# A change to a kernel

A Trainium2 kernel in raw Bass. Each change is traced through the code before it is run; then its result is given, and at the end why.

## The inputs

From the reference program:

~~~python
kernel_name = 'mk_decoder_preln_d2_seqx_r8_a92c1d'
~~~

The reference program's inputs, by name, type and shape:

~~~text
x: float32 [8, 256, 128]
ctx_2048: float32 [8, 256, 256]
mask_BxS2_fk1: float32 [8, 256]
mask_BxS2_ik0: int32 [8, 256]
L0_attn_Wq: float32 [128, 64]
L0_attn_Wk: float32 [128, 64]
L0_attn_Wv: float32 [128, 128]
L0_attn_Wg: float32 [128, 128]
L0_attn_Wgk1: float32 [128, 16]
L0_attn_Wgk2: float32 [16, 64]
L0_attn_bgk2: float32 [64]
L0_attn_norm_w: float32 [16]
L0_attn_Wo: float32 [128, 128]
L0_xattn_W_src: float32 [256, 256]
L0_xattn_b_src: float32 [256]
L0_xattn_W_tgt: float32 [128, 128]
L0_xattn_b_tgt: float32 [128]
L0_xattn_W_out: float32 [128, 256]
L0_xattn_b_out: float32 [128]
L0_ffn_router_w: float32 [128, 8]
L0_ffn_router_b: float32 [8]
L0_ffn_w1: float32 [8, 128, 1024]
L0_ffn_w2: float32 [8, 512, 128]
L1_attn_W_DQ: float32 [128, 32]
L1_attn_W_UQ: float32 [32, 128]
L1_attn_W_QR: float32 [32, 64]
L1_attn_W_DKV: float32 [128, 32]
L1_attn_W_UK: float32 [32, 128]
L1_attn_W_UV: float32 [32, 128]
L1_attn_W_KR: float32 [128, 4]
L1_attn_W_O: float32 [128, 128]
L1_xattn_b: float32 [1]
L1_ffn_w_gate: float32 [128, 8]
L1_ffn_b_gate: float32 [8]
L1_ffn_W1: float32 [8, 128, 512]
L1_ffn_b1: float32 [8, 512]
L1_ffn_W2: float32 [8, 512, 128]
L1_ffn_b2: float32 [8, 128]
~~~

## The kernel

This version passes the check below. Parts that the changes do not touch are left out, as marked.

~~~python
import numpy as np
import concourse.bass as bass
from concourse import mybir
from contextlib import ExitStack
FP32 = mybir.dt.float32
BF16 = mybir.dt.bfloat16
I32 = mybir.dt.int32
U32 = mybir.dt.uint32
ALU = mybir.AluOpType
ACT = mybir.ActivationFunctionType
AX = mybir.AxisListType
B, T, D, DC = 8, 256, 128, 256
P = 128
TILES = B * T // P
QT = 4
QN = QT * P
QUADS = TILES // QT
QB = QN // T
CHUNK = 64
GH, DK, DV = 8, 8, 16
XH, XD = 8, 16
STRIP = 32
XG = XH // 4
Q_PARTS = (0, 0, 0, None, 1, 1, 2)
K_PARTS = (0, 1, 2, None, 0, 1, 0)
SLOT_ROWS = len(Q_PARTS) * XD
ROW_BIAS = 3 * XD
ROW_MAX = ROW_BIAS + 1
MH, MD, MR, ML = 16, 8, 4, 32
MG = MH // 4
EXP, F = 8, 512
SLOTS = 24
EPS = 1e-5
BIG = 1e30
CLIP = 80.0
X_COLS, M_COLS = D + XH, D + MH
CONST_PLAN = [("ident", 128), ("chunk_mask", 128), ("tri", 128), ("ones", 128), ("head_mask", 8),
# ... lines 38 to 41 left out
WEIGHT_PLAN = [("wq", 128), ("wk", 128), ("wv", 128), ("wg", 128), ("wgk1", 16), ("wgk2", 128), ("bgk", 1),
# ... lines 43 to 47 left out
def columns(plan):
    at, out = 0, {}
    for name, n in plan:
        out[name] = (at, n)
        at += n
    return out, at
CC, CN = columns(CONST_PLAN)
WC, WN = columns(WEIGHT_PLAN)
def build(nc, A):
    ctx = ExitStack()
    with ctx:
        def sb(name, shape, dt=FP32):
            return ctx.enter_context(nc.sbuf_tensor(name, shape, dt))
        sems = {}
        def S(name):
            if name not in sems:
                sems[name] = ctx.enter_context(nc.semaphore(name))
            return sems[name]
        cst = sb("cst", [P, CN])
        wts = sb("wts", [P, WN])
        def C(name, rows=P, r0=0):
            a, n = CC[name]
            return cst[r0:r0 + rows, a:a + n]
        def W(name, rows=P, r0=0):
            a, n = WC[name]
            return wts[r0:r0 + rows, a:a + n]
# ... lines 74 to 95 left out
        oT = sb("oT", [P, QN])
        ctxT = sb("ctxT", [P, 2, QN])
        mask_row = sb("mask_row", [P, B * T])
        mask_bias = sb("mask_bias", [1, B * T], BF16)
# ... lines 100 to 102 left out
        mask_i = mask_row[:, :].bitcast(I32)
        qa = sb("qa", [P, MG, QN])
        ka = sb("ka", [P, MG, QN])
        vm = sb("vm", [P, QT, MH, STRIP])
        vx = vm[:, :, 0:XH, :]
# ... lines 108 to 111 left out
        sel_kp = sb("sel_kp", [P, 3, XH, P], BF16)
        q_parts = sb("q_parts", [P, 3, QN], BF16)
        k_parts = sb("k_parts", [P, 3, QN], BF16)
        qs, ks0 = (t[:, :, :].rearrange("p g t -> p (g t)").bitcast(BF16).rearrange("p (h t) -> p h t", h=XH)
                   for t in (qa, ka))
        neg_max = sb("neg_max", [P, QT, XH])
        nm_rest = sb("nm_rest", [P, QT, XH])
        nm_parts = sb("nm_parts", [P, QT, 3, XH], BF16)
        nm_rows = sb("nm_rows", [3 * XH, QN], BF16)
        lr, absz, negz, cum = (
            pT[0:rows, c // 2, c % 2 * QN:(c % 2 + 1) * QN] for c, rows in enumerate((16, P, P, P)))
        eb, enb, ke, kd = (qa[:, g, :] for g in range(MG))
        lat, tq, xo0, xo1 = (t[:, :, :].rearrange("p a b -> p (a b)") for t in (gate, vg, o_sb, o_sq))
# ... lines 125 to 144 left out
        pos = sb("pos", [P, TILES], U32)
        slot_ge = sb("slot_ge", [P, SLOTS, EXP])
        slot_f = sb("slot_f", [P, SLOTS])
        slot_e = sb("slot_e", [P, SLOTS], I32)
        zeros = sb("zeros", [P, D])
        w1 = sb("w1", [P, EXP * 2 * F])
        w2 = sb("w2", [P, EXP * 4 * D])
        ks1 = w2[:, 4 * QN:8 * QN].bitcast(BF16).rearrange("p (h t) -> p h t", h=XH)
        ks = (ks0, ks1)
        w1b, w2b = w1[:, 0:EXP * F], w1[:, EXP * F:2 * EXP * F]
        hidT = pT[:, 0, :].rearrange("p (s f) -> p s f", s=2)
        xs, xsT, ys = (pT[:, 1, k * 256:(k + 1) * 256].rearrange("p (s d) -> p s d", s=2) for k in range(3))
        act_a = am[:, 0, :, :].rearrange("p h i -> p (h i)").rearrange("p (s f) -> p s f", s=2)
        hid = am[:, 1, :, :].rearrange("p h i -> p (h i)").rearrange("p (s f) -> p s f", s=2)
        ps = ctx.enter_context(nc.psum_tensor("ps", [P, 8, 512], FP32))
        def bank(b, rows=P, r0=0):
            return ps[r0:r0 + rows, b, :]
        ident = C("ident")
        block = ctx.enter_context(nc.Block())
        def tri3(ap, k):
            return ap.rearrange("p (a b) -> p a b", a=k)
        def dve_wait(v, sem, value):
            v.wait_ge(sem, value)
            v.memset(unused[0:1, 0:1], 0.0)
        def dve_ln(v, n):
            for j in range(QT):
                v.bn_stats(stats[:, j, :], xq[:, j, :]).then_inc(S("ln_stats"), 1)
            dve_wait(v, S("ln_stats"), (n + 1) * QT)
            for j in range(QT):
                i = v.bn_aggr(mv[:, j, :], stats[:, j, :])
            i.then_inc(S("ln_mv"), 1)
            v.wait_ge(S("ln_rstd"), n + 1)
            v.wait_ge(S("ln_mv"), n + 1)
            for j in range(QT):
                v.tensor_scalar(xn[:, j, :], xq[:, j, :], mv[:, j, 0:1], rstd[:, j:j + 1],
                                ALU.subtract, ALU.mult).then_inc(S("ln_xn"), 1)
        def pool_ln(g, n):
            g.wait_ge(S("ln_mv"), n + 1)
            g.tensor_tensor(ve[:, :], mv[:, :, 1], C("eps")[:, 0:QT], ALU.add).then_inc(S("ln_ve"), 1)
            g.wait_ge(S("ln_ve"), n + 1)
            g.tensor_tensor(rstd[:, :], ve[:, :], C("neg_half")[:, 0:QT], ALU.pow).then_inc(S("ln_rstd"), 1)
        def pe_ln(pe, n, b):
            for j in range(QT):
                pe.wait_ge(S("ln_xn"), n * QT + j + 1)
                i = pe.transpose(bank(b)[:, j * P:(j + 1) * P], xn[:, j, :], ident)
            i.then_inc(S("ln_xnT_ps"), 1)
        def act_ln(a, n, b):
            a.wait_ge(S("ln_xnT_ps"), n + 1)
            a.activation(xnT[:, :], bank(b), ACT.Copy).then_inc(S("ln_xnT"), 1)
# ... lines 194 to 209 left out
            def scores(j):
                pe.wait_ge(S("qe_bd"), n * QT + j + 1)
                if j == 3:
                    pe.wait_ge(S("kdn"), n + 1)
                pe.matmul(bank(j), ke_bd[:, j, :], qe_bd[:, j % 2, :, :], start=True, stop=True)\
                  .then_inc(S("sc_ps"), 1)
            def outputs(j):
                b, t = j // 2, j % 2
                pe.wait_ge(S("am"), 2 * (n * QT + j + 1))
                if j == 2:
                    pe.wait_ge(S("silu"), n + 1)
                for h in range(GH):
                    i = pe.matmul(bank(5 + b, STRIP, STRIP * (h % 4))[:, h // 4 * T + t * P:h // 4 * T + (t + 1) * P],
                                  vx[:, j, h, :], am[:, j % 2, h, :], start=True, stop=True, skip_group_check=True)
                i.then_inc(S("o_ps"), 1)
# ... lines 225 to 270 left out
        def chunks(ap, odd):
            return ap.rearrange("p (j c t) -> p j c t", c=2, t=CHUNK)[:, :, odd, :]
# ... lines 273 to 308 left out
        def dve_gla(v, n):
# ... lines 310 to 327 left out
            eb3 = eb.rearrange("p (c t) -> p c t", t=CHUNK)
            last = eb3[:, :, CHUNK - 1:CHUNK].broadcast_to([P, QN // CHUNK, CHUNK])
            v.tensor_tensor(kd.rearrange("p (c t) -> p c t", t=CHUNK),
                            ke.rearrange("p (c t) -> p c t", t=CHUNK), last, ALU.mult).then_inc(S("kd"), 1)
            def masked(j):
                v.wait_ge(S("sc_ps"), n * QT + j + 1)
                if j >= 2:
                    v.wait_ge(S("o_ps"), n * QT + j - 1)
                for r in (0, CHUNK):
                    v.tensor_tensor(am[r:r + CHUNK, j % 2, :, r:r + CHUNK],
                                    bank(j, CHUNK, r).rearrange("p (h i) -> p h i", h=GH),
                                    C("chunk_mask", CHUNK, r)[:, r:r + CHUNK].unsqueeze(1)
                                    .broadcast_to([CHUNK, GH, CHUNK]), ALU.mult).then_inc(S("am"), 1)
# ... lines 341 to 380 left out
        def pool_gla(g, n):
            g.wait_ge(S("qe"), n + 1)
            for j in range(QT):
                if j >= 2:
                    g.wait_ge(S("sc_ps"), n * QT + j - 1)
                g.tensor_tensor(qe_bd[:, j % 2, :, :],
                                qe[:, j, :].unsqueeze(1).broadcast_to([P, GH, CHUNK]),
                                C("head_mask").unsqueeze(2).broadcast_to([P, GH, CHUNK]), ALU.mult)\
                 .then_inc(S("qe_bd"), 1)
            g.wait_ge(S("silu"), n + 1)
            g4 = gate[:, :, :].rearrange("p a (h d) -> p (a h) d", d=DV)
            g.tensor_tensor(g4, g4, W("norm_w").unsqueeze(1).broadcast_to([P, QT * GH, DV]), ALU.mult)\
             .then_inc(S("gw"), 1)
            for b in range(QB):
                hs = slice(2 * b * GH, 2 * (b + 1) * GH)
                g.wait_ge(S("ss"), QB * n + b + 1)
                g.tensor_tensor(ss[:, hs], ss[:, hs], C("eps")[:, hs], ALU.add).then_inc(S("ss_e"), 1)
                g.wait_ge(S("ss_e"), QB * n + b + 1)
                g.tensor_tensor(rs[:, hs], ss[:, hs], C("neg_half")[:, hs], ALU.pow).then_inc(S("rs"), 1)
        UB = XH // 2
        UX = QB * UB
        def unit(e):
            return e // UB, 2 * (e % UB)
        ORDER = [("M", 0), ("M", 1), ("M", 2), ("M", 3), ("N", 0), ("M", 4), ("M", 5), ("E", 0), ("M", 6),
                 ("E", 1), ("M", 7), ("E", 2), ("N", 1), ("E", 3), ("E", 4), ("E", 5), ("E", 6), ("E", 7)]
        SCORES = [k for k in ORDER if k[0] != "N"]
        def pair(kind, e):
            return 2 * (SCORES.index((kind, e)) % 3)
        PACK_BANKS = {"k": (2, 4, 6, 7, 2, 4, 6, 7), "q": (6, 7, 4, 5, 6, 7, 6, 7)}
        def pe_project(pe, n):
            pe.wait_ge(S("ctx_in"), 16 * (n + 1))
            for half in range(2):
                i = pe.matmul(bank(3), W("x_k")[:, half * P:(half + 1) * P], ctxT[:, half, :],
                              start=(half == 0), stop=(half == 1))
            i.then_inc(S("xk_ps"), 1)
            for j in range(QT):
                o = bank(5)[:, j * P:(j + 1) * P]
                for half in range(2):
                    pe.matmul(o, ctxT[:, half, j * P:(j + 1) * P], W("x_v")[:, half * P:(half + 1) * P],
                              start=(half == 0), stop=False)
                i = pe.matmul(o, C("ones", 1), W("x_vb", 1), start=False, stop=True)
            i.then_inc(S("xv_ps"), 1)
        def pe_pack(pe, side, n, h):
# ... lines 424 to 429 left out
            if side == "q":
                for part, (lo, rows) in enumerate(((0, 64), (64, 32), (96, 16))):
                    i = pe.matmul(bank(banks[h], rows, lo), sel_qp[:, h, lo:lo + rows], q_parts[:, part, :],
                                  start=True, stop=True)
            else:
                for part in range(3):
                    i = pe.matmul(bank(banks[h]), sel_kp[:, part, h, :], k_parts[:, part, :],
                                  start=(part == 0), stop=(part == 2))
            i.then_inc(S(side + "_slots_ps"), 1)
        def pe_keys(pe, n):
            for h in range(XH):
                pe_pack(pe, "k", n, h)
        def pe_xattn(pe, n, layer):
# ... lines 443 to 446 left out
            def before(k):
                at = SCORES.index(k)
                if at == 0:
                    pe.wait_ge(S("mask_row_in"), 16 * (n + 1))
                if at < UB:
                    pe.wait_ge(S("q_slots"), XH * n + 2 * at + 2)
                if at >= 3:
                    kind, e = SCORES[at - 3]
                    pe.wait_ge(S("mx_read" if kind == "M" else "ex_read"), UX * n + e + 1)
            def max_scores(e):
                b, h0 = unit(e)
                before(("M", e))
                for jj in range(2):
                    for qt in range(2):
                        q0 = b * T + qt * P
                        i = pe.matmul(bank(pair("M", e) + jj)[:, qt * T:(qt + 1) * T],
                                      qs[0:SLOT_ROWS, h0 + jj, q0:q0 + P],
                                      kl[0:SLOT_ROWS, h0 + jj, b * T:(b + 1) * T], start=True, stop=True)
                i.then_inc(S("mx_ps"), 1)
            def exp_scores(e):
                b, h0 = unit(e)
                before(("E", e))
                if e % UB == 0:
                    pe.wait_ge(S("max_in"), 48 * (QB * n + b + 1))
                for jj in range(2):
                    for kt in range(2):
                        k0 = b * T + kt * P
                        i = pe.matmul(bank(pair("E", e) + jj)[:, kt * T:(kt + 1) * T],
                                      kl[0:SLOT_ROWS, h0 + jj, k0:k0 + P],
                                      qs[0:SLOT_ROWS, h0 + jj, b * T:(b + 1) * T], start=True, stop=True)
                i.then_inc(S("ex_ps"), 1)
            def max_rows(b):
                pe.wait_ge(S("nm_parts"), QB * n + b + 1)
                for t in range(2):
                    i = pe.matmul(bank(6 + b, 3 * XH)[:, t * P:(t + 1) * P],
                                  nm_parts[:, 2 * b + t, :, :].rearrange("p l h -> p (l h)"), ident_b[:, :],
                                  start=True, stop=True)
                i.then_inc(S("nm_ps"), 1)
            def values(e):
# ... lines 486 to 489 left out
                if e == 0:
                    pe.wait_ge(S("xva"), n + 1)
                for jj in range(2):
                    g, r = (h0 + jj) // 4, STRIP * ((h0 + jj) % 4)
# ... lines 494 to 499 left out
            def to_tokens(b):
                pe.wait_ge(S("xo"), QB * n + b + 1)
                for t in range(2):
                    for g in range(XG):
                        i = pe.matmul(bank(2 + b)[:, t * X_COLS:(t + 1) * X_COLS],
                                      on[b][:, g * T + t * P:g * T + (t + 1) * P],
                                      C("x_sel")[:, g * X_COLS:(g + 1) * X_COLS], start=(g == 0), stop=(g == XG - 1))
                i.then_inc(S("x_tokens"), 1)
# ... lines 508 to 538 left out
        def act_parts(a, side, n, src, scale, ready, count):
            parts = q_parts if side == "q" else k_parts
            a.wait_ge(S(ready), count)
            a.activation(parts[:, 0, :], src, ACT.Copy, scale=scale).then_inc(S(side + "_part0"), 1)
            a.wait_ge(S(side + "_rest"), n + 1)
            a.activation(parts[:, 1, :], rest[side], ACT.Copy).then_inc(S(side + "_part1"), 1)
        def dve_parts(v, side, n, src, scale):
            parts = q_parts if side == "q" else k_parts
            v.wait_ge(S(side + "_part0"), n + 1)
            v.scalar_tensor_tensor(rest[side], src, scale, parts[:, 0, :], ALU.mult, ALU.subtract)\
             .then_inc(S(side + "_rest"), 1)
            v.wait_ge(S(side + "_rest"), n + 1)
            v.wait_ge(S(side + "_part1"), n + 1)
            v.tensor_tensor(parts[:, 2, :], rest[side], parts[:, 1, :], ALU.subtract)\
             .then_inc(S(side + "_part2"), 1)
        def act_slots(a, side, n, layer):
            out, ones = (qs, "q_one") if side == "q" else (ks[layer], "k_ones")
            for h in range(XH):
                a.wait_ge(S(side + "_slots_ps"), XH * n + h + 1)
                a.activation(out[0:SLOT_ROWS, h, :], bank(PACK_BANKS[side][h], SLOT_ROWS), ACT.Identity,
                             bias=C(ones, SLOT_ROWS)).then_inc(S(side + "_slots"), 1)
        def act_key_part(a, part, n, q, layer):
            if part == 1:
                a.wait_ge(S("k_rest"), n + 1)
                a.activation(k_parts[:, 1, :], rest["k"], ACT.Copy).then_inc(S("k_part1"), 1)
                return
            if layer == 0:
                a.wait_ge(S("kf"), n + 1)
            else:
                a.wait_ge(S("k_in"), 16 * (q + 1))
            a.activation(k_parts[:, 0, :], kf if layer == 0 else ctxT[:, 0, :], ACT.Copy)\
             .then_inc(S("k_part0"), 1)
        def dve_keys(v, n, q):
            v.wait_ge(S("xk_ps"), n + 1)
            v.scalar_tensor_tensor(kf, bank(3), W("x_kb"), mask_row[:, bass.ds(q * QN, QN)], ALU.add, ALU.mult)\
             .then_inc(S("kf"), 1)
        def dve_key_parts(v, n, q):
            dve_parts(v, "k", n, kf, 1.0)
            v.wait_ge(S("xv_ps"), n + 1)
            m = mask_col[:, bass.ds(q * QT, QT)].unsqueeze(2).unsqueeze(3).broadcast_to([P, QT, XH, XD])
            v.tensor_tensor(xv[0][:, :, :, 0:XD], bank(5).rearrange("p (a h d) -> p a h d", a=QT, h=XH), m,
                            ALU.mult).then_inc(S("xva"), 1)
        def pool_key_parts(g, n, q):
            g.wait_ge(S("k_part0"), n + 1)
            g.tensor_tensor(rest["k"], ctxT[:, 0, :], k_parts[:, 0, :], ALU.subtract).then_inc(S("k_rest"), 1)
            g.wait_ge(S("k_rest"), n + 1)
            g.wait_ge(S("k_part1"), n + 1)
            g.tensor_tensor(k_parts[:, 2, :], rest["k"], k_parts[:, 1, :], ALU.subtract)\
             .then_inc(S("k_part2"), 1)
        def act_xattn(a, n, q, layer):
            MX = QB * MH // 2
            act_parts(a, "q", n, qf, float(XD) ** -0.5, "qf", n + 1)
            act_slots(a, "q", n, layer)
            if layer == 1:
                a.wait_ge(S("v_in"), 16 * (q + 1))
                a.wait_ge(S("mpv"), MX * (q + 1))
                a.activation(vx[:, :, :, 0:XD], ctxT[:, 1, :].rearrange("p (a h d) -> p a h d", a=QT, h=XH),
                             ACT.Copy).then_inc(S("xva"), 1)
            def copy_values(b):
                a.wait_ge(S("pv"), UX * n + UB * (b + 1))
                a.activation(on[b], bank(6 + b), ACT.Copy).then_inc(S("xo"), 1)
# ... lines 600 to 622 left out
        def dve_xattn(v, n, q, layer):
            cols = bass.ds(q * QN, QN)
            if layer == 0:
                v.wait_ge(S("xq_ps"), n + 1)
                v.scalar_tensor_tensor(qf, bank(1), W("x_qb"), mask_row[:, cols], ALU.add, ALU.mult)\
                 .then_inc(S("qf"), 1)
            else:
                v.wait_ge(S("ln_xnT"), 3 * n + 2)
                hb = has[:, bass.ds(q * QB, QB)].unsqueeze(2).broadcast_to([P, QB, T])
                v.tensor_tensor(tri3(qf, QB), tri3(xnT[:, :], QB), hb, ALU.mult).then_inc(S("qf"), 1)
            v.wait_ge(S("qf"), n + 1)
            dve_parts(v, "q", n, qf, float(XD) ** -0.5)
            STEPS = 4 + layer
            def minus_max(b):
                step = [layer * 4 * QB * QUADS + STEPS * (QB * q + b)]
                def done(i):
                    step[0] += 1
                    i.then_inc(S("nm_step"), 1)
                    v.wait_ge(S("nm_step"), step[0])
# ... lines 642 to 671 left out
            for b in range(QB):
                xb = xq[:, 2 * b:2 * b + 2, :]
                if layer == 0:
                    v.wait_ge(S("xout_ps"), QB * n + b + 1)
                    v.tensor_tensor(xb, xb, bank(b)[:, 0:T].rearrange("p (a d) -> p a d", a=2), ALU.add)\
                     .then_inc(S("x2"), 1)
                else:
                    v.wait_ge(S("xon"), QB * n + b + 1)
                    v.tensor_tensor(xb, xb, gate[:, 2 * b:2 * b + 2, :], ALU.add).then_inc(S("x2"), 1)
            v.wait_ge(S("x2"), QB * (n + 1))
        def sp_xattn(sp, n, q, layer):
            sp.wait_ge(S("k_slots"), XH * (n + 1))
            sp.dma_start(ks[layer][ROW_BIAS:ROW_BIAS + 1, :, :],
                         mask_bias[:, bass.ds(q * QN, QN)].unsqueeze(1).broadcast_to([1, XH, QN]))\
              .then_inc(S("mask_row_in"), 16)
            for b in range(QB):
                sp.wait_ge(S("nm_rows"), QB * n + b + 1)
                for part in range(3):
                    sp.dma_start(qs[ROW_MAX + part:ROW_MAX + part + 1, :, b * T:(b + 1) * T],
                                 nm_rows[part * XH:(part + 1) * XH, b * T:(b + 1) * T]).then_inc(S("max_in"), 16)
        MU = MH // 2
        MX = QB * MU
        p_part = [pT[:, c // 2, c % 2 * 512:(c % 2 + 1) * 512] for c in range(4)]
        m_on = [xo0, xo1] + [pT[:, 0, c * 512:(c + 1) * 512] for c in range(2)]
        M_RING = 4
        key_ring = w2[:, 0:M_RING * 2 * T].rearrange("p (u j t) -> p u j t", u=M_RING, j=2)
        def m_head(u, jj):
            hp = u % MU
            return u // MU, hp // 2, STRIP * (2 * (hp % 2) + jj)
        def m_pair(u):
            return 2 * (u % 2)
        def m_bank(b, g):
            return 4 + 2 * b + g // 2
# ... lines 705 to 741 left out
            def values(u):
                b, hp = u // MU, u % MU
                pe.wait_ge(S("mp"), MX * n + u + 1)
                for jj in range(2):
                    r, g = STRIP * (2 * (hp % 2) + jj), hp // 2
                    o = bank(m_bank(b, g), STRIP, r)[:, g % 2 * T:(g % 2 + 1) * T]
                    p = pT[:, u % 3, jj * 512:jj * 512 + 3 * P]
                    pe.matmul(o, vm[:, 2 * b, 2 * hp + jj, :], p[:, 0:T], start=True, stop=False,
                              skip_group_check=True)
                    i = pe.matmul(o[:, P:T], vm[:, 2 * b + 1, 2 * hp + jj, :], p[:, T:T + P], start=False,
                                  stop=True, skip_group_check=True)
                i.then_inc(S("mpv"), 1)
# ... lines 754 to 788 left out
            def copy_values(b):
                a.wait_ge(S("mpv"), MX * n + MU * (b + 1))
                for c in range(2 * b, 2 * b + 2):
                    a.activation(m_on[c], bank(4 + c), ACT.Copy).then_inc(S("mo"), 1)
            def ring(u):
                if u >= M_RING:
                    a.wait_ge(S("ms_ps"), MX * n + u - M_RING + 1)
                for jj in range(2):
                    b, g, r = m_head(u, jj)
                    i = a.activation(key_ring[r:r + STRIP, u % M_RING, jj, :],
                                     ka[r:r + STRIP, g, b * T:(b + 1) * T], ACT.Copy)
                i.then_inc(S("key_ring"), 1)
# ... lines 801 to 819 left out
            def rope(name):
                return C(name).unsqueeze(1).broadcast_to([P, QB, T])
# ... lines 822 to 856 left out
        def pe_router(pe, n, layer):
            pe.wait_ge(S("ln_xnT"), 3 * n + 3)
            for j in range(QT):
                i = pe.matmul(bank(1)[:, j * EXP:(j + 1) * EXP], xnT[:, j * P:(j + 1) * P],
                              W("r%d_w" % layer), start=True, stop=True)
            i.then_inc(S("lg_ps"), 1)
        def dve_router(v, n, q, layer):
            tiles = bass.ds(q * QT, QT)
            v.wait_ge(S("lg_ps"), n + 1)
            v.tensor_tensor(lg[:, tiles, :], bank(1)[:, 0:QT * EXP].rearrange("p (a e) -> p a e", a=QT),
                            W("r%d_b" % layer).unsqueeze(1).broadcast_to([P, QT, EXP]), ALU.add)\
             .then_inc(S("lg"), 1)
            v.tensor_copy(x_all[:, tiles, :], xq[:, :, :]).then_inc(S("x_saved"), 1)
            v.wait_ge(S("xn_saved"), n + 1)
        def act_router(a, n, q):
            a.wait_ge(S("ln_xn"), QT * 3 * (n + 1))
            a.activation(xn_all[:, bass.ds(q * QT, QT), :], xn[:, :, :], ACT.Copy).then_inc(S("xn_saved"), 1)
        def pe_sort(pe, layer):
            pe.wait_ge(S("onehot"), layer + 1)
            oh = onehot[:, :, :].rearrange("p t e -> p (t e)")
            pe.matmul(bank(0)[:, 0:P], C("tri"), oh, start=True, stop=True)
            pe.matmul(bank(1)[:, 0:P], C("ones"), oh, start=True, stop=True).then_inc(S("rank_ps"), 1)
        def act_sort(a, layer):
            a.wait_ge(S("lless"), layer + 1)
            a.activation(lex[:, :, :], lg[:, :, :], ACT.Exp).then_inc(S("lex"), 1)
        SORT_STEPS = 18
        def dve_sort(v, layer):
            step = [layer * SORT_STEPS]
            def done(i):
                step[0] += 1
                i.then_inc(S("sort"), 1)
                v.wait_ge(S("sort"), step[0])
            def over(ap, shape, axis):
                return ap.unsqueeze(axis).broadcast_to(shape)
# ... lines 891 to 923 left out
            if layer == 0:
                v.memset(slot_f[:, :], 0.0).then_inc(S("ys"), 2)
                v.wait_ge(S("ys"), 2)
            se = [P, SLOTS, EXP]
            done(v.tensor_tensor(slot_ge[:, :, :], over(C("slot_iota"), se, 2), over(ends[:, :], se, 1), ALU.is_ge))
            done(v.tensor_reduce(slot_f[:, :], slot_ge[:, :, :], AX.X, ALU.add))
            if layer == 0:
                for s in range(2):
                    v.memset(ys[:, s, :], 0.0).then_inc(S("y_out%d" % s), 16)
            v.tensor_scalar(slot_e[:, :], slot_f[:, :], float(EXP - 1), None, ALU.min).then_inc(S("slots"), 1)
        TURNS = SLOTS // 2
        def pool_scatter(g, layer):
            g.wait_ge(S("pos"), layer + 1)
            g.wait_ge(S("xn_saved"), QUADS * (layer + 1))
            g.wait_ge(S("zeroed"), 16)
            for t in range(TILES):
                g.indirect_dma_start(A["sorted_x"], bass.IndirectOffsetOnAxis(ap=pos[:, t:t + 1], axis=0),
                                     xn_all[:, t, :], None).then_inc(S("scattered"), 16)
        def pool_gather(g, layer):
            for s in range(2):
                g.wait_ge(S("y_out%d" % s), 16 * ((layer + 1) * TURNS + 1))
            for t in range(TILES):
                g.indirect_dma_start(xn_all[:, t, :], None, A["sorted_y"],
                                     bass.IndirectOffsetOnAxis(ap=pos[:, t:t + 1], axis=0))\
                 .then_inc(S("gathered"), 16)
        def sp_experts(sp, layer):
            sp.wait_ge(S("scattered"), 16 * TILES * (layer + 1))
            for s in range(2):
                sp.dma_start(xs[:, s, :], A["sorted_x"][s * P:(s + 1) * P, :]).then_inc(S("xs_in%d" % s), 16)
            with sp.Fori(0, TURNS - 1) as i:
                n = i + layer * TURNS
                for s in range(2):
                    sp.wait_ge(S("xsT_ps"), 2 * n + s + 1)
                    sp.dma_start(xs[:, s, :], A["sorted_x"][bass.ds((i * 2 + 2 + s) * P, P), :])\
                      .then_inc(S("xs_in%d" % s), 16)
                for s in range(2):
                    sp.wait_ge(S("ys"), 2 * n + s + 3)
                    sp.dma_start(A["sorted_y"][bass.ds((i * 2 + s) * P, P), :], ys[:, s, :])\
                      .then_inc(S("y_out%d" % s), 16)
            for s in range(2):
                sp.wait_ge(S("ys"), 2 * TURNS * (layer + 1) + 1 + s)
                sp.dma_start(A["sorted_y"][(SLOTS - 2 + s) * P:(SLOTS - 1 + s) * P, :], ys[:, s, :])\
                  .then_inc(S("y_out%d" % s), 16)
        def pe_experts(pe, layer):
            pe.wait_ge(S("slots"), layer + 1)
            pe.wait_ge(S("w_in"), 32 * (layer + 1))
            with pe.Fori(0, TURNS) as i:
                n = i + layer * TURNS
                es = [pe.value_load(slot_e[0:1, bass.ds(i * 2 + s, 1)], min_val=0, max_val=EXP - 1)
                      for s in range(2)]
                for s in range(2):
                    pe.wait_ge(S("ys"), 2 * n + s + 1)
                    pe.wait_ge(S("xs_in%d" % s), 16 * (n + 1))
                    pe.transpose(bank(4 * s)[:, 0:P], xs[:, s, :], ident).then_inc(S("xsT_ps"), 1)
                for s in range(2):
                    pe.wait_ge(S("xsT"), 2 * n + s + 1)
                    if layer == 0:
                        for half in range(2):
                            k = pe.matmul(bank(4 * s + 1 + half), xsT[:, s, :],
                                          w1[:, bass.ds(es[s] * (2 * F) + half * F, F)], start=True, stop=True)
                    else:
                        k = pe.matmul(bank(4 * s + 1), xsT[:, s, :], w1b[:, bass.ds(es[s] * F, F)],
                                      start=True, stop=True)
                    k.then_inc(S("h_ps"), 1)
                for s in range(2):
                    pe.wait_ge(S("hid"), 2 * n + s + 1)
                    for j in range(4):
                        k = pe.transpose(bank(4 * s + 3)[:, j * P:(j + 1) * P], hid[:, s, j * P:(j + 1) * P], ident)
                    k.then_inc(S("hT_ps"), 1)
                for s in range(2):
                    pe.wait_ge(S("hidT"), 2 * n + s + 1)
                    wsrc = w2 if layer == 0 else w2b
                    for j in range(4):
                        k = pe.matmul(bank(4 * s)[:, 0:D], hidT[:, s, j * P:(j + 1) * P],
                                      wsrc[:, bass.ds(es[s] * (4 * D) + j * D, D)], start=(j == 0), stop=(j == 3))
                    k.then_inc(S("y_ps"), 1)
        def act_experts(a, layer):
            a.wait_ge(S("slots"), layer + 1)
            with a.Fori(0, TURNS) as i:
                n = i + layer * TURNS
                if layer == 1:
                    es = [a.value_load(slot_e[0:1, bass.ds(i * 2 + s, 1)], min_val=0, max_val=EXP - 1)
                          for s in range(2)]
                for s in range(2):
                    a.wait_ge(S("xsT_ps"), 2 * n + s + 1)
                    a.activation(xsT[:, s, :], bank(4 * s)[:, 0:P], ACT.Copy).then_inc(S("xsT"), 1)
                for s in range(2):
                    a.wait_ge(S("h_ps"), 2 * n + s + 1)
                    if layer == 0:
                        a.activation(act_a[:, s, :], bank(4 * s + 1), ACT.Silu).then_inc(S("silu_a"), 1)
                    else:
                        a.activation(hid[:, s, :], bank(4 * s + 1), ACT.Copy).then_inc(S("hid"), 1)
                for s in range(2):
                    a.wait_ge(S("hT_ps"), 2 * n + s + 1)
                    if layer == 0:
                        a.activation(hidT[:, s, :], bank(4 * s + 3), ACT.Copy).then_inc(S("hidT"), 1)
                    else:
                        for j in range(4):
                            k = a.activation(hidT[:, s, j * P:(j + 1) * P], bank(4 * s + 3)[:, j * P:(j + 1) * P],
                                             ACT.Relu, bias=W("b1")[:, bass.ds(es[s] * 4 + j, 1)])
                        k.then_inc(S("hidT"), 1)
        def dve_experts(v, layer):
            v.wait_ge(S("slots"), layer + 1)
            with v.Fori(0, TURNS) as i:
                n = i + layer * TURNS
                if layer == 1:
                    es = [v.value_load(slot_e[0:1, bass.ds(i * 2 + s, 1)], min_val=0, max_val=EXP - 1)
                          for s in range(2)]
                if layer == 0:
                    for s in range(2):
                        v.wait_ge(S("silu_a"), 2 * n + s + 1)
                        v.tensor_tensor(hid[:, s, :], bank(4 * s + 2), act_a[:, s, :], ALU.mult)\
                         .then_inc(S("hid"), 1)
                for s in range(2):
                    v.wait_ge(S("y_ps"), 2 * n + s + 1)
                    v.wait_ge(S("y_out%d" % s), 16 * (n + 1))
                    if layer == 0:
                        v.tensor_copy(ys[:, s, :], bank(4 * s)[:, 0:D]).then_inc(S("ys"), 1)
                    else:
                        v.tensor_tensor(ys[:, s, :], bank(4 * s)[:, 0:D], W("b2")[:, bass.ds(es[s] * D, D)],
                                        ALU.add).then_inc(S("ys"), 1)
        def dve_combine(v, q, layer):
            tiles = bass.ds(q * QT, QT)
            y = xn_all[:, tiles, :]
            p = prob[:, tiles].unsqueeze(2).broadcast_to([P, QT, D])
            v.wait_ge(S("gathered"), 16 * TILES * (layer + 1))
            if layer == 0:
                v.wait_ge(S("x_saved"), QUADS + q)
            v.tensor_tensor(y, y, p, ALU.mult).then_inc(S("yp"), 1)
            v.wait_ge(S("yp"), q + layer * QUADS + 1)
            out = xq[:, :, :] if layer == 0 else x_all[:, tiles, :]
            v.tensor_tensor(out, y, x_all[:, tiles, :], ALU.add).then_inc(S("x_next"), 1)
        @block.sync
        def _(sp):
            sp.dma_start(cst[:, :], A["consts"]).then_inc(S("consts_in"), 16)
            sp.dma_start(wts[:, :], A["weights"]).then_inc(S("weights_in"), 16)
            sp.dma_start(xq[:, :, :], A["x"][:, 0:QT, :]).then_inc(S("x_in"), 16)
            sp.dma_start(mask_row[:, :], A["mask"].broadcast_to([P, B * T])).then_inc(S("mask_in"), 16)
            sp.dma_start(mask_col[:, :], A["mask_col"]).then_inc(S("mask_in"), 16)
            sp.dma_start(ctxT[:, :, :], A["ctxT"][:, :, 0:QN]).then_inc(S("ctx_in"), 16)
            sp.wait_ge(S("zeros"), 1)
            sp.dma_start(A["sorted_x"].rearrange("(s p) d -> p s d", p=P),
                         zeros[:, :].unsqueeze(1).broadcast_to([P, SLOTS, D])).then_inc(S("zeroed"), 16)
            sp.dma_start(w1[:, :], A["w1_0"]).then_inc(S("w_in"), 16)
            sp.dma_start(w2[:, :], A["w2_0"]).then_inc(S("w_in"), 16)
            sp.dma_start(x_all[:, QT:, :], A["x"][:, QT:, :]).then_inc(S("x_in"), 16)
            with sp.Fori(0, QUADS - 1) as q:
                sp.wait_ge(S("xv_ps"), q + 1)
                sp.dma_start(ctxT[:, :, :], A["ctxT"][:, :, bass.ds((q + 1) * QN, QN)]).then_inc(S("ctx_in"), 16)
                sp_xattn(sp, q, q, 0)
            sp_xattn(sp, QUADS - 1, QUADS - 1, 0)
            sp.wait_ge(S("x_saved"), QUADS)
            sp.dma_start(mask_i[:, :],
                         A["mask_i"].broadcast_to([P, B * T])).then_inc(S("mask_in"), 16)
            sp_experts(sp, 0)
            sp.wait_ge(S("y_ps"), SLOTS)
            sp.dma_start(w1b, A["w1_1"]).then_inc(S("w_in"), 16)
            sp.dma_start(w2b, A["w2_1"]).then_inc(S("w_in"), 16)
            with sp.Fori(0, QUADS) as q:
                sp.wait_ge(S("k_part2"), QUADS + q)
                sp.wait_ge(S("xva"), QUADS + q)
                sp.dma_start(ctxT[:, 0, :], A["ctxT"][:, 0, bass.ds(q * QN, QN)]).then_inc(S("k_in"), 16)
                sp.dma_start(ctxT[:, 1, :].rearrange("p (a d) -> p a d", a=QT),
                             A["ctxv"][:, bass.ds(q * QT, QT), :]).then_inc(S("v_in"), 16)
                sp_xattn(sp, q + QUADS, q, 1)
            sp_experts(sp, 1)
            with sp.Fori(0, QUADS) as q:
                sp.wait_ge(S("x_next"), QUADS + q + 1)
                sp.dma_start(A["out"][:, bass.ds(q * QT, QT), :], x_all[:, bass.ds(q * QT, QT), :]).then_inc(S("out_written"), 16)
            sp.wait_ge(S("out_written"), 16 * QUADS)
        @block.gpsimd
        def _(g):
            g.memset(zeros[:, :], 0.0).then_inc(S("zeros"), 1)
            g.memset(am[:, :, :, :], 0.0).then_inc(S("cleared"), 1)
            g.memset(ke_bd[:, :, :], 0.0).then_inc(S("cleared"), 1)
            g.memset(sel_kp[:, :, :, :], 0.0).then_inc(S("cleared"), 1)
            g.memset(sel_qp[:, :, :], 0.0).then_inc(S("cleared"), 1)
            g.memset(vm[:, :, :, :], 1.0).then_inc(S("filled"), 1)
            g.wait_ge(S("consts_in"), 16)
            g.wait_ge(S("weights_in"), 16)
            with g.Fori(0, QUADS) as q:
                pool_ln(g, 3 * q)
                pool_gla(g, q)
                pool_ln(g, 3 * q + 1)
                pool_ln(g, 3 * q + 2)
            pool_scatter(g, 0)
            g.wait_ge(S("y_ps"), SLOTS)
            g.memset(w2[:, 0:8 * T], 0.0).then_inc(S("ring_clear"), 1)
            pool_key_parts(g, QUADS, 0)
            pool_gather(g, 0)
            def quad(q, last):
                n = q + QUADS
                for k in range(3):
                    pool_ln(g, 3 * n + k)
                if not last:
                    g.wait_ge(S("x2"), QB * (n + 1))
                    pool_key_parts(g, n + 1, q + 1)
            with g.Fori(0, QUADS - 1) as q:
                quad(q, False)
            quad(QUADS - 1, True)
            pool_scatter(g, 1)
            pool_gather(g, 1)
        @block.scalar
        def _(a):
            a.wait_ge(S("consts_in"), 16)
            a.wait_ge(S("weights_in"), 16)
            a.wait_ge(S("cleared"), 2)
            def quad(q, layer, last):
                n = q + layer * QUADS
                act_slots(a, "k", n, layer)
                act_ln(a, 3 * n, 0)
                act_gla(a, q) if layer == 0 else act_mla(a, q)
                act_ln(a, 3 * n + 1, 0)
                act_xattn(a, n, q, layer)
                if layer == 1 and not last:
                    act_key_part(a, 0, n + 1, q + 1, 1)
                act_ln(a, 3 * n + 2, 0)
                if layer == 0 and not last:
                    act_key_part(a, 0, n + 1, q + 1, 0)
                act_router(a, n, q)
                if not last:
                    act_key_part(a, 1, n + 1, q + 1, layer)
            for layer in range(2):
                for part in range(2):
                    act_key_part(a, part, layer * QUADS, 0, layer)
                with a.Fori(0, QUADS - 1) as q:
                    quad(q, layer, False)
                quad(QUADS - 1, layer, True)
                act_sort(a, layer)
                act_experts(a, layer)
                if layer == 0:
                    a.wait_ge(S("ring_clear"), 1)
        @block.tensor
        def _(pe):
            pe.wait_ge(S("consts_in"), 16)
            pe.wait_ge(S("weights_in"), 16)
            pe.wait_ge(S("selections"), 8)
            def quad(q, layer, last):
                n = q + layer * QUADS
                pe_keys(pe, n)
                pe_ln(pe, 3 * n, 0)
                pe_gla(pe, q) if layer == 0 else pe_mla(pe, q)
                pe_ln(pe, 3 * n + 1, 0)
                pe_xattn(pe, n, layer)
                if layer == 0 and not last:
                    pe.wait_ge(S("x2"), QB * (n + 1))
                    pe_project(pe, n + 1)
                pe_ln(pe, 3 * n + 2, 0)
                pe_router(pe, n, layer)
            pe_project(pe, 0)
            for layer in range(2):
                with pe.Fori(0, QUADS - 1) as q:
                    quad(q, layer, False)
                quad(QUADS - 1, layer, True)
                pe_sort(pe, layer)
                pe_experts(pe, layer)
        @block.vector
        def _(v):
            v.wait_ge(S("filled"), 1)
            v.wait_ge(S("consts_in"), 16)
            v.wait_ge(S("weights_in"), 16)
            v.wait_ge(S("cleared"), 4)
            v.tensor_copy(ident_b[:, :], ident).then_inc(S("selections"), 1)
            dims = ident.rearrange("p (h d) -> p h d", h=XH)
            for slot, (qp, kp) in enumerate(zip(Q_PARTS, K_PARTS)):
                if qp is not None:
                    at = slice(slot * XD, (slot + 1) * XD)
                    v.tensor_copy(sel_qp[:, :, at], dims)
                    v.tensor_copy(sel_kp[:, kp, :, at], dims).then_inc(S("selections"), 1)
            v.wait_ge(S("mask_in"), 32)
            v.tensor_scalar(mask_bias[:, :], mask_row[0:1, :], 1.0, BIG, ALU.subtract, ALU.mult)\
             .then_inc(S("selections"), 1)
            v.wait_ge(S("selections"), 8)
            dve_keys(v, 0, 0)
            dve_key_parts(v, 0, 0)
            v.wait_ge(S("x_in"), 32)
            def quad(q, last):
                dve_ln(v, 3 * q)
                dve_gla(v, q)
                dve_ln(v, 3 * q + 1)
                dve_xattn(v, q, q, 0)
                dve_ln(v, 3 * q + 2)
                if not last:
                    dve_keys(v, q + 1, q + 1)
                dve_router(v, q, q, 0)
                if not last:
                    v.wait_ge(S("x_saved"), q + 1)
                    v.tensor_copy(xq[:, :, :], x_all[:, bass.ds((q + 1) * QT, QT), :]).then_inc(S("x_out"), 1)
                    dve_key_parts(v, q + 1, q + 1)
                    v.wait_ge(S("x_out"), q + 1)
            with v.Fori(0, QUADS - 1) as q:
                quad(q, False)
            quad(QUADS - 1, True)
            dve_sort(v, 0)
            v.wait_ge(S("mask_in"), 48)
            v.tensor_copy(mask_row[:, :], mask_i[:, :]).then_inc(S("mask1"), 1)
            v.wait_ge(S("mask1"), 1)
            m3 = mask_row[:, :].rearrange("p (b t) -> p b t", b=B)
            v.tensor_reduce(has[:, :], m3, AX.X, ALU.max).then_inc(S("mask1"), 1)
            v.wait_ge(S("mask1"), 2)
            v.tensor_scalar(nothas[:, :], has[:, :], -1.0, 1.0, ALU.mult, ALU.add).then_inc(S("mask1"), 1)
            v.wait_ge(S("mask1"), 3)
# ... lines 1226 to 1230 left out
            dve_experts(v, 0)
            with v.Fori(0, QUADS) as q:
                n = q + QUADS
                dve_combine(v, q, 0)
# ... lines 1235 to 1242 left out
            dve_experts(v, 1)
            with v.Fori(0, QUADS) as q:
                dve_combine(v, q, 1)
def constants():
    c = np.zeros((P, CN), np.float32)
    def put(name, a, r0=0):
        at, n = CC[name]
        a = np.asarray(a, np.float32)
        c[r0:r0 + a.shape[0], at:at + n] = a.reshape(a.shape[0], n)
# ... lines 1252 to 1258 left out
    put("block_mask", k[:, None] // DK == (p // DV)[None])
    put("reset", np.broadcast_to(np.arange(QN) % CHUNK != 0, (P, QN)))
    lim = np.where(p[:, None] <= p[None], CLIP, -BIG)
    put("clip_mask", lim)
# ... lines 1263 to 1271 left out
    put("q_rope", np.concatenate([np.tile(cos4, (MH, 1)), np.tile(sin4, (MH, 1))]))
    def to_tokens(heads, size):
        sel = np.zeros((P, heads // 4, D + heads), np.float32)
        for h in range(heads):
            for d in range(size):
                sel[STRIP * (h % 4) + d, h // 4, h * size + d] = 1.0
            sel[STRIP * (h % 4) + XD, h // 4, D + h] = 1.0
        return sel
# ... lines 1280 to 1289 left out
    put("iota8m", np.broadcast_to(e - EXP, (P, EXP)))
    put("slot_iota", np.broadcast_to(np.arange(SLOTS), (P, SLOTS)))
    put("scan_reset", np.broadcast_to(np.arange(P) % TILES != 0, (P, P)))
    put("neg_half", np.full((P, 32), -0.5))
# ... lines 1294 to 1298 left out
def weights(I):
    w = np.zeros((P, WN), np.float32)
    def put(name, a):
        at, n = WC[name]
        w[0:a.shape[0], at:at + n] = a.reshape(a.shape[0], n)
    def strips(m, heads, size, rows=P, r0=0):
        out = np.zeros((rows, heads // 4, 4, STRIP), np.float32)
        out[r0:r0 + m.shape[0], :, :, 0:size] = m.reshape(m.shape[0], heads // 4, 4, size)
        return out.reshape(rows, heads // 4, P)
    swap = np.arange(MR) ^ 1
    put("wq", np.tile(I["L0_attn_Wq"], (1, 2)))
    put("wk", np.tile(I["L0_attn_Wk"], (1, 2)))
# ... lines 1311 to 1313 left out
    put("wgk2", np.tile(I["L0_attn_Wgk2"], (1, 2)))
    put("bgk", np.tile(I["L0_attn_bgk2"], 2)[:, None])
# ... lines 1316 to 1352 left out
def kernel(**inputs):
    import numpy as np
    import concourse.bacc as bacc
    from concourse import mybir
    from concourse.bass_utils import run_bass_kernel_spmd
    I = {k: np.asarray(v) for k, v in inputs.items()}
    ctx = I["ctx_2048"].reshape(TILES, P, DC)
    ctxT = I["ctx_2048"].reshape(B * T, 2, P).transpose(2, 1, 0)
    arrays = {
        "x": I["x"].reshape(TILES, P, D).transpose(1, 0, 2),
        "ctxT": ctxT,
        "ctxv": ctx[:, :, D:].transpose(1, 0, 2),
        "mask": I["mask_BxS2_fk1"].reshape(1, B * T),
        "mask_col": I["mask_BxS2_fk1"].reshape(TILES, P).T,
# ... lines 1367 to 1375 left out
    feed, A = {}, {}
    for name, a in arrays.items():
        a = np.ascontiguousarray(a)
        feed["in_" + name] = a
        A[name] = nc.dram_tensor("in_" + name, a.shape, mybir.dt.from_np(a.dtype), kind="ExternalInput").ap()
    for name in ("sorted_x", "sorted_y"):
        A[name] = nc.dram_tensor(name, (SLOTS * P, D), mybir.dt.float32, kind="Internal").ap()
    A["out"] = nc.dram_tensor("out_x", (P, TILES, D), mybir.dt.float32, kind="ExternalOutput").ap()
# ... lines 1384 to 1388 left out
~~~

## The check

Each version is built for the chip and then run in the instruction-level simulator with its race detector on. The run must end, and the outputs must be finite and agree with the reference within bounds. A version can fail by a data race, a semaphore race, a deadlock, NaN or inf, wrong values, a read of memory that it has not written, or a refusal by the build. The simulator fills memory that was never written with NaN and refuses most reads of bytes that still belong to an earlier tile.

## Change 1, to the kernel above

~~~diff
--- before.py
+++ after.py
@@ -1053,6 +1053,12 @@
             v.wait_ge(S("yp"), q + layer * QUADS + 1)
             out = xq[:, :, :] if layer == 0 else x_all[:, tiles, :]
             v.tensor_tensor(out, y, x_all[:, tiles, :], ALU.add).then_inc(S("x_next"), 1)
+        def sp_context(sp, q):
+            sp.wait_ge(S("k_part2"), QUADS + q)
+            sp.wait_ge(S("xva"), QUADS + q)
+            sp.dma_start(ctxT[:, 0, :], A["ctxT"][:, 0, bass.ds(q * QN, QN)]).then_inc(S("k_in"), 16)
+            sp.dma_start(ctxT[:, 1, :].rearrange("p (a d) -> p a d", a=QT),
+                         A["ctxv"][:, bass.ds(q * QT, QT), :]).then_inc(S("v_in"), 16)
         @block.sync
         def _(sp):
             sp.dma_start(cst[:, :], A["consts"]).then_inc(S("consts_in"), 16)
@@ -1072,6 +1078,7 @@
                 sp.dma_start(ctxT[:, :, :], A["ctxT"][:, :, bass.ds((q + 1) * QN, QN)]).then_inc(S("ctx_in"), 16)
                 sp_xattn(sp, q, q, 0)
             sp_xattn(sp, QUADS - 1, QUADS - 1, 0)
+            sp_context(sp, 0)
             sp.wait_ge(S("x_saved"), QUADS)
             sp.dma_start(mask_i[:, :],
                          A["mask_i"].broadcast_to([P, B * T])).then_inc(S("mask_in"), 16)
@@ -1079,13 +1086,10 @@
             sp.wait_ge(S("y_ps"), SLOTS)
             sp.dma_start(w1b, A["w1_1"]).then_inc(S("w_in"), 16)
             sp.dma_start(w2b, A["w2_1"]).then_inc(S("w_in"), 16)
-            with sp.Fori(0, QUADS) as q:
-                sp.wait_ge(S("k_part2"), QUADS + q)
-                sp.wait_ge(S("xva"), QUADS + q)
-                sp.dma_start(ctxT[:, 0, :], A["ctxT"][:, 0, bass.ds(q * QN, QN)]).then_inc(S("k_in"), 16)
-                sp.dma_start(ctxT[:, 1, :].rearrange("p (a d) -> p a d", a=QT),
-                             A["ctxv"][:, bass.ds(q * QT, QT), :]).then_inc(S("v_in"), 16)
+            with sp.Fori(0, QUADS - 1) as q:
                 sp_xattn(sp, q + QUADS, q, 1)
+                sp_context(sp, q + 1)
+            sp_xattn(sp, 2 * QUADS - 1, QUADS - 1, 1)
             sp_experts(sp, 1)
             with sp.Fori(0, QUADS) as q:
                 sp.wait_ge(S("x_next"), QUADS + q + 1)
@@ -1106,10 +1110,11 @@
                 pool_gla(g, q)
                 pool_ln(g, 3 * q + 1)
                 pool_ln(g, 3 * q + 2)
+            g.wait_ge(S("x2"), QB * QUADS)
+            pool_key_parts(g, QUADS, 0)
             pool_scatter(g, 0)
             g.wait_ge(S("y_ps"), SLOTS)
             g.memset(w2[:, 0:8 * T], 0.0).then_inc(S("ring_clear"), 1)
-            pool_key_parts(g, QUADS, 0)
             pool_gather(g, 0)
             def quad(q, last):
                 n = q + QUADS
@@ -1143,12 +1148,15 @@
                 act_router(a, n, q)
                 if not last:
                     act_key_part(a, 1, n + 1, q + 1, layer)
+            for part in range(2):
+                act_key_part(a, part, 0, 0, 0)
             for layer in range(2):
-                for part in range(2):
-                    act_key_part(a, part, layer * QUADS, 0, layer)
                 with a.Fori(0, QUADS - 1) as q:
                     quad(q, layer, False)
                 quad(QUADS - 1, layer, True)
+                if layer == 0:
+                    for part in range(2):
+                        act_key_part(a, part, QUADS, 0, 1)
                 act_sort(a, layer)
                 act_experts(a, layer)
                 if layer == 0:
@@ -1177,6 +1185,8 @@
                 quad(QUADS - 1, layer, True)
                 pe_sort(pe, layer)
                 pe_experts(pe, layer)
+                if layer == 0:
+                    pe.wait_ge(S("ys"), SLOTS + 2)
         @block.vector
         def _(v):
             v.wait_ge(S("filled"), 1)
~~~

### Trace

**Step 1. The hunks.**
- `sp_context(sp, q)` is a new helper. It waits on `k_part2` and `xva`, then loads `ctxT[:, 0, :]` (`k_in`) and `ctxT[:, 1, :]` (`v_in`).
- SP calls `sp_context(sp, 0)` after the last layer 0 `sp_xattn`, before the `mask_i` load and the experts.
- The SP layer 1 loop becomes `sp_xattn(q)` then `sp_context(q + 1)` for three trips, then a last `sp_xattn`.
- Pool waits for `x2 >= QB * QUADS` and runs `pool_key_parts(g, QUADS, 0)` before `pool_scatter(g, 0)`. It touches `ctxT`, `rest["k"]` and `k_parts`.
- ACT runs its two layer 1 key parts for quad 0 after the last layer 0 quad, before `act_sort(a, 0)`.
- PE waits for `ys >= SLOTS + 2` after `pe_experts(pe, 0)`.

**Step 2. Constants.** TILES = 2048/128 = 16, QT = 4, QUADS = 4, QN = 512, QB = 2, SLOTS = 24, TURNS = 12, XH = 8.

**Step 3. May `ctxT` be overwritten this early?** Its printed layer 0 readers are the matmuls of `pe_project`, n = 0..3. The DMA waits for `k_part2 >= 4` and `xva >= 4`. The fourth `xva` is in `dve_key_parts(v, 3, 3)`, behind `v.wait_ge(S("xv_ps"), n + 1)` with n = 3. That increment sits on the last projection matmul, and matmuls complete in program order, so the `xk_ps` group is also done. The earlier `ctx_in` loads landed before those matmuls, by `16 * (n + 1)`. The overwrite is closed by `xva`.

**Step 4. SP loop by hand.** Before, trip q waited for 4+q, loaded quad q, then ran `sp_xattn(q + QUADS, q, 1)`.
- New: the prologue loads quad 0 at 4.
- Trip 0 runs xattn n = 4, then waits for 5 and loads quad 1.
- Trip 1 waits for 6 and loads quad 2.
- Trip 2 runs n = 6, waits for 7 and loads quad 3.
- The tail runs n = 7.

There are four loads in all, so `k_in` and `v_in` end at 64, matching waits of `16 * (q + 1)`. Each later load still waits for Pool's `k_part2`, which follows Pool's read of `ctxT[:, 0, :]`, and for ACT's `xva`, which is attached to the read of `ctxT[:, 1, :]`. Only one `k_in` load is in flight at a time, so no increment can fill another's count.

**Step 5. ACT's early key parts.** `act_key_part(a, 0, 4, 0, 1)` waits for `k_in >= 16` and writes `k_parts[:, 0, :]`. Could PE still be reading the old `k_parts`? `act_slots(a, "k", 3, 0)` earlier on ACT waited for `k_slots_ps >= 32`, the last pack of quad 3. DVE's last access is at `k_part2` = 4, which precedes the load. Part 1 waits for `k_rest >= 5`, from Pool. The first-layer call with n = 0, q = 0, layer 0 is the same as before. Three calls from the loop plus one prologue give four, then the fifth here, so the numbering holds.

**Step 6. Pool's early key parts.** `x2 >= 8` is reached by four layer 0 quads of two. `k_part0 >= 5` then orders the read of `ctxT`, because ACT saw `k_in`. The write to `rest["k"]` follows DVE's use of it by `k_part2 >= 4` → `k_in` → `k_part0`. `k_rest` is incremented four times by DVE and then by Pool; the same chain orders them, so no wait can be met by the wrong one. The operands are SBUF, as in the layer 1 loop.

**Step 7. Does `rest["k"]` alias something live?** Its definition is left out. The layer 1 loop already runs `pool_key_parts` after `x2`, beside the third norm and router, and the new site has that same guard. The new neighbours are sort and experts. Experts use `pT`, `am`, `w1` and `w2`; the early memset of `ys` is in `pT`. Whether an unseen alias meets them cannot be shown, and the printed lines show none. `k_parts` and `ctxT` are own allocations, and no printed expert or sort line writes either.

**Step 8. Does a cycle arise?** ACT holds `act_sort` until `k_rest` = 5. Pool needs `x2` = 8 and ACT's `k_part0`. ACT's needs `k_in`, for which SP must finish `sp_xattn(3)`; its `k_slots` and `nm_rows` come from quad 3 and do not depend on sort. DVE's router waits for `xn_saved`, issued by ACT before its key parts. Sort needs `lex`, which comes after. Pool then reaches the scatter wait for `pos`. No cycle.

**Step 9. What did the late load order before?** Formerly `k_in` followed `sp_experts(sp, 0)`, whose last waits are `ys >= 25` and `26`. That put layer 1's key packing behind DVE's final read of `bank(4 * s)`. `PACK_BANKS["k"]` is (2, 4, 6, 7, ...), so bank 4, read by the last copy to `ys[:, 1, :]`, would now be exposed. The Trainium skill's PSUM page says two engines on one bank and quadrant at once raise a collision. Now PE itself waits for `ys >= 26`. Supply: memset 2, plus 12 × 2 = 24, total 26, reached exactly. The next `ys` increment needs layer 1 experts on PE, so the wait is unambiguous, and DVE's last copy does not need PE past `y_ps`. Closed.

**Step 10. Banks 2, 6, 7.** Bank 7 is read by ACT for `hidT`, which precedes `y_ps`, hence `ys`. Banks 2 and 6 are read by DVE for `hid`, before the same chain. Closed by data order.

**Step 11. `ks1` in `w2`.** ACT writes it in `act_slots` of n = 4, behind `ring_clear`, which Pool issues after `y_ps >= 24`. The layer 0 weights in `w2` are therefore no longer read. The ring memset covers columns 0..2047 and `ks1` columns 2048..4095. The layer 1 expert weights land in `w1`, behind SP's own `y_ps` wait.

**Step 12. Mask bias.** SP's read of `mask_bias` in layer 1 still follows SP's `ys` waits in `sp_experts`, and DVE's experts are issued after the mask block. Lines 1226 to 1230 are left out, but that relation is unaltered. The `mask_i` load keeps its `x_saved` wait.

**Step 13. Gather.** `pool_gather` keeps its own `y_out` waits of 16 × 13 = 208. Removing the key parts ahead of it removes nothing it relied on.

**Step 14. Weighing.** No printed line gives a fault. The riskiest new access is PE packing keys into bank 4 straight after the experts, closed by `pe.wait_ge(S("ys"), SLOTS + 2)`. The remaining doubt is an unseen alias of `rest["k"]`. The forecast is that the version passes.

Verdict before the run: it passes the check (chance of passing: 88 in 100).

### Result

The version passed the check.

## Why change 1 passed

A near version failed with a data race:

~~~text
PsumBankConflict: PSUM bank conflict (core 0): DVE READ(ps) and the earlier PE WRITE(ps) both use PSUM bank 4, partitions 0-31, and nothing orders them: the earlier instruction is PE instruction #1404 and engine DVE is only synchronized with PE instructions through #1398.
Prior Instruction I-2595 :  PE Matmult out=[dt.float32@ps_set+2048:[[4096, 128], [1, 512]]] in=[dt.bfloat16@k_parts_set+1024:[[1536, 128], [1, 512]], dt.bfloat16@sel_kp_set+2176:[[3072, 128], [1, 128]]] start_tensor_calc=False stop_tensor_calc=True tile_size=(128, 128) tile_position=(0, 0)  update:S[k_slots_ps]++1
[cut]
~~~

From that version to this one:

~~~diff
--- before.py
+++ after.py
@@ -1186,4 +1186,6 @@
                 pe_sort(pe, layer)
                 pe_experts(pe, layer)
+                if layer == 0:
+                    pe.wait_ge(S("ys"), SLOTS + 2)
         @block.vector
         def _(v):
~~~

Change 1 lets layer 1's first key parts be made before the layer 0 experts, so PE can reach `pe_keys` for quad 4 straight after `pe_experts(pe, 0)`. There the second pack, h = 1, writes bank 4 (`PACK_BANKS["k"]` starts 2, 4), while DVE may still be reading `bank(4 * s)[:, 0:D]` with s = 1.

The loop's own waits stop short. In the last trip PE waits for `ys` 23 and 24, but the two last copies raise it to 25 and 26. The added `pe.wait_ge(S("ys"), SLOTS + 2)` asks for 26: 2 from the memset and 24 from the copies. The last copy carries the final increment, so the pack starts after its read.

The near version lacks only that wait. Its message names a DVE read of bank 4 and the PE matmul that reads `k_parts_set+1024` and `sel_kp_set+2176`, which is part 2 and h = 1 (2·8·128 + 128 = 2176). The message does not print the DVE read. The one added wait, on the final `ys` count, removes the conflict, which fits the last `ys` copy from bank 4. The numbers fit too: two packs of three matmuls lie between #1398 and #1404.

Before change 1, `k_in` came after `sp_experts(sp, 0)`, whose last waits are `ys` 25 and 26. That protected bank 4, given that the left-out waits of `pe_pack` hold the packing until its key parts are made. The rule comes from the message, and the PSUM page agrees: two engines on one bank and quadrant must be ordered. The chip effect is not run.

The trace in hindsight. The forecast was right. Step 9 decided it: it found the lost `ys` ordering through `k_in`, named bank 4, and counted 2 + 12 × 2 = 26. The near version's bank 4 message confirms that exposure.



Step 7 rested on left-out lines, the definition of `rest["k"]`; the pass reports no clash there in the simulator, without showing the layout. Step 9's claim that the late load held back the key packing also leans on the left-out waits of `pe_pack`. Step 5's claim about the old `k_parts` does not, since `k_slots_ps` >= 32 is raised by the last matmul that reads them.

To carry over. When operand preparation is moved ahead of a phase, check which PSUM reads the old, later load kept apart from the next phase's matmuls. Here the experts' last DVE copy needed its own PE wait on the final `ys` count, because the loop's waits reach only 24 of 26.
